# A change to a kernel

A Trainium2 kernel in raw Bass. Each change is traced through the code before it is run; then its result is given, and at the end why.

## The inputs

From the reference program:

~~~python
kernel_name = 'mk_adj_preln_d4_adj_r2_e82a8a'
~~~

The reference program's inputs, by name, type and shape:

~~~text
x: float32 [4096, 128]
adj: float32 [4096, 4096]
L0_gnn_weight: float32 [128, 128]
L0_gnn_bias: float32 [128]
L1_gnn_W: float32 [128, 128]
L1_gnn_b: float32 [128]
L2_gnn_W: float32 [128, 128]
L2_gnn_b: float32 [128]
L3_gnn_W: float32 [128, 256]
L3_gnn_b: float32 [128]
~~~

## The kernel

This version passes the check below. Parts that the changes do not touch are left out, as marked.

~~~python
import concourse.bass as bass
from concourse import mybir
from contextlib import ExitStack
import math
import numpy as np
P = 128
class Chain:
    def __init__(self, engine, semaphore, per_round):
        self.engine, self.semaphore, self.per_round = engine, semaphore, per_round
    def start(self, n):
        self.base, self.k = n * self.per_round, 0
    def step(self, instruction, apart=None):
        self.k += 1
        instruction.then_inc(self.semaphore, 1)
        self.engine.wait_ge(self.semaphore, self.base + self.k)
        if apart is not None:
            apart()
    def end(self):
        assert self.k == self.per_round, (self.k, self.per_round)
def gnn_program(nc, x, adj, adjT, weights, bias_rows, bias0_col, h1_rows, out):
    f32, u32 = mybir.dt.float32, mybir.dt.uint32
    ALU, ACT, AX = mybir.AluOpType, mybir.ActivationFunctionType, mybir.AxisListType
    N, D = x.shape
    NT = N // P
    W = 512
    T = W // P
    NB = N // W
    NSLOT = 4
    KPS = NT // NSLOT
    TOPK = 32
    LN_EPS = 1e-5
    MAXNORM = float(np.float32(1.0 - 0.004))
    ART_MAX = math.atanh(MAXNORM)
    ART_CLIP = float(np.float32(1.0 - 1e-7))
    TINY = 1e-15
    TINY2 = TINY * TINY
    SERIES_BELOW = 0.1
    LOWEST = -3.4028234663852886e38
# ... lines 39 to 42 left out
    with ExitStack() as ctx:
        def sb(name, shape, dt=f32):
            return ctx.enter_context(nc.sbuf_tensor(name, shape, dt))
        def sem(name):
            return ctx.enter_context(nc.semaphore(name))
        ring = sb("ring", [P, NSLOT, KPS, W])
        resid = sb("resid", [P, NT, D])
        xa = sb("xa", [P, NT, D])
# ... lines 51 to 79 left out
        ps = [ctx.enter_context(nc.psum_tensor(f"ps{b}", [P, W], f32)) for b in range(8)]
        BACK, HTP, WOUT, DOT = ps[2], ps[3], ps[4], ps[5]
# ... lines 82 to 84 left out
        slot_free = [sem(f"slot_free{s}") for s in range(NSLOT)]
        chain, bias_norm, bias_std, bias_tanh = sem("chain"), sem("bias_norm"), sem("bias_std"), sem("bias_tanh")
        hbc_ready, vcol_psum, vcol_ready = sem("hbc_ready"), sem("vcol_psum"), sem("vcol_ready")
        LN_KEYS = ("chain", "var", "std", "scale", "applied")
        ln = {k: sem(f"ln_{k}") for k in LN_KEYS}
        ln2 = {k: sem(f"ln2_{k}") for k in LN_KEYS}
        hTp_ready, hT_copied = sem("hTp_ready"), sem("hT_copied")
        wout_ready, wout_taken = sem("wout_ready"), sem("wout_taken")
        hnorm_done, mx_copied, mxnorm_done = sem("hnorm_done"), sem("mx_copied"), sem("mxnorm_done")
        mob = {k: (sem(f"mob_{k}_in"), sem(f"mob_{k}_out")) for k in ("norms", "ln_x", "tanh", "hn", "ln_h")}
        xa_scaled, xa_ready = sem("xa_scaled"), sem("xa_ready")
        acc_taken, back_ready, back_taken = sem("acc_taken"), sem("back_ready"), sem("back_taken")
        relu_ready = sem("relu_ready")
        p1_chain = sem("p1_chain")
        u_norms, u_std, vn_ready, vn_tanh = sem("u_norms"), sem("u_std"), sem("vn_ready"), sem("vn_tanh")
        x1_ready, hl_ready, hl_stored = sem("x1_ready"), sem("hl_ready"), sem("hl_stored")
        nat_in = [sem(f"nat_in{i}") for i in range(2)]
        top_chain, idx_ready = sem("top_chain"), sem("idx_ready")
        gathered = [sem(f"gathered{i}") for i in range(2)]
        gmax_ready, x2_ready = sem("gmax_ready"), sem("x2_ready")
        acc2_copied, y1_psum, y1_ready, xb_ready = sem("acc2_copied"), sem("y1_psum"), sem("y1_ready"), sem("xb_ready")
        silu_ready, x3_ready = sem("silu_ready"), sem("x3_ready")
        self_psum, self_ready, self_added = sem("self_psum"), sem("self_ready"), sem("self_added")
        h3_copied, out_ready, out_stored = sem("h3_copied"), sem("out_ready"), sem("out_stored")
        block = ctx.enter_context(nc.Block())
        def flat(ap):
            return ap.rearrange("p t c -> p (t c)")
        def blk(buf, b):
            return buf[:, b * T:(b + 1) * T, :] if isinstance(b, int) else buf[:, bass.ds(b * T, T), :]
        def tile(buf, t):
            return buf[:, t, :]
        def spread(row, count):
            return row.rearrange("p (o c) -> p o c", o=1).broadcast_to([P, count, D])
        def block_done(eng, product, b):
            eng.wait_ge(slot_free[NSLOT - 1], NB * product + b + 1)
        @block.sync
        def _(sp):
            sp.dma_start(resid[:, :, :], x_v).then_inc(x_in, 16)
            sp.dma_start(wt[:, :, :], weights.rearrange("w k c -> k w c")).then_inc(consts, 16)
            sp.dma_start(flat(bc[:, :, :]), bias_rows.partition_broadcast(P)).then_inc(consts, 16)
            sp.dma_start(b0c[:, :], bias0_col).then_inc(consts, 16)
            def load_blocks(product):
                with sp.Fori(0, NB) as b:
                    for s in range(NSLOT):
                        sp.wait_ge(slot_free[s], NB * product + b)
                        sp.dma_start(ring[:, s, :, :], adjT_slot[s][:, :, bass.ds(b * W, W)])\
                          .then_inc(slot_full[s], 16)
            load_blocks(0)
            with sp.Fori(0, NB) as r:
                for s in range(NSLOT):
                    sp.wait_ge(slot_free[s], NB + r)
                    sp.dma_start(ring[:, s, :, :].rearrange("p k i -> p (k i)"),
                                 adjT[bass.ds((r * NSLOT + s) * P, P), :]).then_inc(slot_full[s], 16)
            load_blocks(2)
            load_blocks(3)
        @block.tensor
        def _(pe):
            pe.wait_ge(id_ready, 1)
            pe.wait_ge(consts, 48)
            pe.wait_ge(hbc_ready, 1)
            nc.tensor.matmul(DOT[:, 8:9], wt[:, 1, :], hbc[:, :], start=True, stop=True).then_inc(vcol_psum, 1)
            pe.wait_ge(vcol_ready, 1)
            def transposes(dst, src, ready):
                for j in range(T):
                    last = nc.tensor.transpose(dst[:, j * P:(j + 1) * P], src(j), ident[:, :])
                last.then_inc(ready, 1)
            def weigh(dst, srcT, w, ready):
                for j in range(T):
                    last = nc.tensor.matmul(dst[:, j * P:(j + 1) * P], srcT[:, j * P:(j + 1) * P], wt[:, w, :],
                                            start=True, stop=True)
                if ready is not None:
                    last.then_inc(ready, 1)
            def h_transposed(n):
                pe.wait_ge(ln["applied"], n + 1)
                pe.wait_ge(hT_copied, n)
                transposes(HTP, lambda j: hblk[:, j, :], hTp_ready)
            with pe.Fori(0, NB) as g:
                h_transposed(g)
                pe.wait_ge(hT_copied, g + 1)
                pe.wait_ge(mx_copied, g)
                weigh(WOUT, hT, 0, None)
                for j in range(T):
                    last = nc.tensor.matmul(DOT[:, j:j + 1], hT[:, j * P:(j + 1) * P], vcol[:, :],
                                            start=True, stop=True)
                last.then_inc(wout_ready, 1)
            def product_block(b, bank, operand, product, operand_ready, steps, bank_waits):
                for s, v in bank_waits:
                    pe.wait_ge(s, v)
                for k in range(NT):
                    if k % KPS == 0:
                        pe.wait_ge(slot_full[k // KPS], 16 * (NB * product + b + 1))
                    if k % T == 0 and operand_ready is not None:
                        pe.wait_ge(operand_ready, k // T + 1)
                    last = nc.tensor.matmul(ps[bank][:, :], operand[:, k, :], ring[:, k // KPS, k % KPS, :],
                                            start=(k == 0), stop=(k == NT - 1))
                    if k % KPS == KPS - 1:
                        last.then_inc(slot_free[k // KPS], 1)
                    if k in steps:
                        steps[k]()
            def product_blocks(n0, product, operand, operand_ready, steps, bank_waits):
                product_block(0, 0, operand, product, operand_ready, {}, bank_waits)
                with pe.Fori(0, NB // 2 - 1) as i:
                    for d in (1, 2):
                        b = 2 * i + d
                        product_block(b, d % 2, operand, product, None, steps(b - 1), [(acc_taken, b + (n0 - 1))])
                product_block(NB - 1, 1, operand, product, None, steps(NB - 2), [(acc_taken, n0 + NB - 2)])
                for step in steps(NB - 1).values():
                    step()
            def u_back(b):
                pe.wait_ge(acc_taken, b + 1)
                pe.wait_ge(back_taken, b)
                transposes(BACK, lambda j: uT[:, 0, j * P:(j + 1) * P], back_ready)
            def h1_product(b):
                pe.wait_ge(hT_copied, NB + b + 1)
                pe.wait_ge(wout_taken, b)
                weigh(WOUT, hT, 2, wout_ready)
            def steps1(b):
                return {6: lambda: u_back(b), 20: lambda: h_transposed(b + NB), 26: lambda: h1_product(b)}
            pe.wait_ge(mx_copied, NB)
            product_blocks(0, 0, xa, xa_ready, steps1, [])
            pe.wait_ge(back_taken, NB)
            pe.wait_ge(hT_copied, 2 * NB)
            pe.wait_ge(wout_taken, NB)
            def product2(r, first, final):
                for s in range(NSLOT):
                    pe.wait_ge(ln2["applied"], r * NSLOT + s + 1)
                    pe.wait_ge(slot_full[s], 16 * (NB + r + 1))
                    for b in range(NB):
                        last = nc.tensor.matmul(ps[b][:, :], hk[:, s % 2, :], ring[:, s, b, :],
                                                start=(first and s == 0), stop=(final and s == NSLOT - 1))
                    last.then_inc(slot_free[s], 1)
            product2(0, True, False)
            with pe.Fori(1, NB - 1) as r:
                product2(r, False, False)
            product2(NB - 1, False, True)
            for b in range(NB):
                pe.wait_ge(acc2_copied, b + 1)
                weigh(ps[b], uT[:, b % 2, :], 3, y1_psum)
            def weigh_neighbours(n, w):
                pe.wait_ge(acc_taken, n + NB + 1)
                pe.wait_ge(wout_taken, n + NB)
                weigh(WOUT, uT[:, 0, :], w, wout_ready)
            def self_product(b):
                pe.wait_ge(hT_copied, 2 * NB + b + 1)
                pe.wait_ge(self_ready, b)
                weigh(BACK, hT, 4, self_psum)
            def steps3(b):
                return {6: lambda: weigh_neighbours(b, 3), 20: lambda: h_transposed(b + 2 * NB),
                        26: lambda: self_product(b)}
            product_blocks(NB, 2, xb, xb_ready, steps3, [(y1_ready, NB)])
            product_blocks(2 * NB, 3, xa, h3_copied, lambda b: {6: lambda: weigh_neighbours(b + NB, 5)},
                           [(acc_taken, 2 * NB - 1)])
        @block.scalar
        def _(act):
            act.wait_ge(bias_norm, 1)
# ... lines 240 to 242 left out
            def ln_std(n, s, width):
                act.wait_ge(s["var"], n + 1)
                nc.scalar.activation(lnv[:, 1, 0:width], lnv[:, 0, 0:width], ACT.Sqrt).then_inc(s["std"], 1)
                act.wait_ge(s["scale"], n + 1)
            def h_block(n, b):
                ln_std(n, ln, T)
                act.wait_ge(hTp_ready, n)
                for j in range(T):
                    last = nc.scalar.activation(hblk[:, j, :], tile(resid, b * T + j), ACT.Relu,
                                                bias=lnv[:, 3, j:j + 1], scale=lnv[:, 2, j:j + 1])
                last.then_inc(ln["applied"], 1)
            def hT_copy(n):
                act.wait_ge(hTp_ready, n + 1)
                nc.scalar.activation(hT[:, :], HTP[:, :], ACT.Copy).then_inc(hT_copied, 1)
            with act.Fori(0, NB) as g:
                act.wait_ge(hnorm_done, g)
                h_block(g, g)
                hT_copy(g)
                act.wait_ge(wout_ready, g + 1)
                nc.scalar.activation(flat(blk(xb, g)), WOUT[:, :], ACT.Copy)
                nc.scalar.activation(pn[:, 2, bass.ds(g * T, T)], DOT[:, 0:T], ACT.Copy).then_inc(mx_copied, 1)
            def function(key, dst, src, func):
                act.wait_ge(mob[key][0], 1)
                nc.scalar.activation(dst, src, func).then_inc(mob[key][1], 1)
# ... lines 267 to 270 left out
            function("ln_h", pv[:, 6:8, :], pv[:, 4:6, :], ACT.Ln)
            def acc_copy(product, b, bank):
                block_done(act, product, b)
                nc.scalar.activation(uT[:, 0, :], ps[bank][:, :], ACT.Copy).then_inc(acc_taken, 1)
            def after1(b, bank):
                act.wait_ge(back_ready, b)
                acc_copy(0, b, bank)
                act.wait_ge(back_ready, b + 1)
                act.wait_ge(x1_ready, b)
                nc.scalar.activation(flat(rblk[:, :, :]), BACK[:, :], ACT.Relu).then_inc(relu_ready, 1)
                for j in range(T):
                    last = nc.scalar.activation(sq_act[:, j, :], BACK[:, j * P:(j + 1) * P], ACT.Square,
                                                accum_out=nb2[:, 0, j:j + 1])
                last.then_inc(back_taken, 1)
                act.wait_ge(u_norms, b + 1)
                nc.scalar.activation(bv[:, 2:4, :], bv[:, 0:2, :], ACT.Sqrt).then_inc(u_std, 1)
                act.wait_ge(vn_ready, b + 1)
                nc.scalar.activation(bv[:, 7, :], bv[:, 6, :], ACT.Tanh).then_inc(vn_tanh, 1)
                h_block(b + NB, b)
                hT_copy(b + NB)
            with act.Fori(0, NB // 2) as i:
                after1(2 * i, 0)
                after1(2 * i + 1, 1)
            def nat_load(t, half):
                act.dma_start(nat[:, half, :], adj[bass.ds(t * P, P), :]).then_inc(nat_in[half], 16)
            def h2_tile(r, s):
                t = r * NSLOT + s
                ln_std(t, ln2, 1)
                if s >= 2:
                    act.wait_ge(slot_free[s - 2], NB + r + 1)
                else:
                    act.wait_ge(slot_free[s + 2], NB + r)
                nc.scalar.activation(hk[:, s % 2, :], tile(resid, t), ACT.Relu, bias=lnv[:, 3, 0:1],
                                     scale=lnv[:, 2, 0:1]).then_inc(ln2["applied"], 1)
            act.dma_start(nat[:, 0, :], adj[0:P, :]).then_inc(nat_in[0], 16)
            act.dma_start(nat[:, 1, :], adj[P:2 * P, :]).then_inc(nat_in[1], 16)
            with act.Fori(0, NB - 1) as r:
                for s in range(NSLOT):
                    act.wait_ge(idx_ready, r * NSLOT + s + 1)
                    nat_load(r * NSLOT + s + 2, s % 2)
                    h2_tile(r, s)
            for s in range(NSLOT):
                if s < 2:
                    act.wait_ge(idx_ready, NT - NSLOT + s + 1)
                    act.dma_start(nat[:, s, :], adj[(NT - 2 + s) * P:(NT - 1 + s) * P, :]).then_inc(nat_in[s], 16)
                h2_tile(NB - 1, s)
            def silu1(b):
                act.wait_ge(y1_ready, b + 1)
                nc.scalar.activation(blk(xb, b), (yblk, rblk)[b % 2][:, :, :], ACT.Silu).then_inc(xb_ready, 1)
            block_done(act, 1, NB - 1)
            for b in range(NB):
# ... lines 322 to 327 left out
            def after3(b, bank):
                act.wait_ge(wout_ready, 2 * NB + b)
                acc_copy(2, b, bank)
                act.wait_ge(wout_taken, b + NB + 1)
                nc.scalar.activation(rblk[:, :, :], yblk[:, :, :], ACT.Silu).then_inc(silu_ready, 1)
                act.wait_ge(h3_copied, b)
                h_block(b + 2 * NB, b)
                hT_copy(b + 2 * NB)
            act.wait_ge(y1_psum, NB)
# ... lines 337 to 344 left out
        def _(dve):
            V = nc.vector
# ... lines 347 to 349 left out
            def row_norm2(acc, a, j=0):
                return V.scalar_tensor_tensor(out=sq_dve[:, j, :], in0=a, scalar=1.0, in1=a,
                                              op0=ALU.mult, op1=ALU.mult, accum_out=acc)
            dve.wait_ge(consts, 48)
            go(row_norm2(bsc[:, 0:1], bc[:, 0, :]))
            V.tensor_scalar(bsc[:, 1:2], bsc[:, 0:1], TINY2, None, ALU.max).then_inc(bias_norm, 1)
            dve.wait_ge(bias_std, 1)
            V.tensor_scalar(bsc[:, 3:4], bsc[:, 2:3], TINY, None, ALU.max).then_inc(bias_std, 1)
            dve.wait_ge(bias_std, 2)
            go(V.reciprocal(bsc[:, 5:6], bsc[:, 3:4]))
            dve.wait_ge(bias_tanh, 1)
            go(V.scalar_tensor_tensor(out=bsc[:, 6:7], in0=bsc[:, 4:5], scalar=MAXNORM, in1=bsc[:, 5:6],
                                      op0=ALU.min, op1=ALU.mult))
            V.tensor_scalar(hbc[:, :], b0c[:, :], bsc[:, 6:7], None, ALU.mult).then_inc(hbc_ready, 1)
            go(V.tensor_scalar(hb[:, :], bc[:, 0, :], bsc[:, 6:7], None, ALU.mult))
            go(row_norm2(bsc[:, 7:8], hb[:, :]))
            dve.wait_ge(vcol_psum, 1)
            V.tensor_copy(vcol[:, :], DOT[:, 8:9]).then_inc(vcol_ready, 1)
            def apart():
                dve.sem_inc(spare_dve, 1)
            ln_chain = {id(s): Chain(dve, s["chain"], 3) for s in (ln, ln2)}
            def ln_stats(n, s, src):
                c, width = ln_chain[id(s)], len(src)
                c.start(n)
                apart()
                for j, a in enumerate(src):
                    last = V.bn_stats(stats[:, j, :], a)
                c.step(last, apart)
                for j in range(width):
                    last = V.bn_aggr(mv[:, j, :], stats[:, j, :])
                c.step(last)
                dve.wait_ge(s["applied"], n)
                V.tensor_scalar(lnv[:, 0, 0:width], mv[:, 0:width, 1], LN_EPS, None, ALU.add).then_inc(s["var"], 1)
                dve.wait_ge(s["std"], n + 1)
                c.step(V.reciprocal(lnv[:, 2, 0:width], lnv[:, 1, 0:width]))
                V.scalar_tensor_tensor(out=lnv[:, 3, 0:width], in0=mv[:, 0:width, 0], scalar=-1.0,
                                       in1=lnv[:, 2, 0:width], op0=ALU.mult, op1=ALU.mult).then_inc(s["scale"], 1)
                c.end()
            def resid_tiles(b):
                return [tile(resid, b * T + j) for j in range(T)]
            def h0_norms(g, before):
                dve.wait_ge(ln["applied"], g + 1)
                dve.wait_ge(mxnorm_done, before)
                for j in range(T):
                    last = row_norm2(pn[:, 0, bass.ds(g * T + j, 1)], hblk[:, j, :], j)
                last.then_inc(hnorm_done, 1)
            def mx_norms(g, before):
                dve.wait_ge(mx_copied, g + 1)
                dve.wait_ge(hnorm_done, before)
                dve.wait_ge(mxnorm_done, g)
                for j in range(T):
                    last = row_norm2(pn[:, 1, bass.ds(g * T + j, 1)], tile(xb, g * T + j), j)
                last.then_inc(mxnorm_done, 1)
            dve.wait_ge(x_in, 16)
            ln_stats(0, ln, resid_tiles(0))
# ... lines 405 to 407 left out
                h0_norms(g, g - 1)
                mx_norms(g - 1, g + 1)
            mx_norms(NB - 1, NB)
            dve.wait_ge(hnorm_done, NB)
            dve.wait_ge(mxnorm_done, NB)
            def col(i):
                return pv[:, i, :]
            def ts(dst, a, s1, op1, s2=None, op2=None):
                go(V.tensor_scalar(dst, a, s1, s2, op1, op2) if op2 is not None else
                   V.tensor_scalar(dst, a, s1, None, op1))
            def stt(dst, a, s, b, op1, op2):
                go(V.scalar_tensor_tensor(out=dst, in0=a, scalar=s, in1=b, op0=op1, op1=op2))
            def tt(dst, a, b, op):
                go(V.tensor_tensor(dst, a, b, op))
# ... lines 422 to 440 left out
            xn, mxn, ratio, s1, q, xy = col(8), col(9), col(10), col(11), pn[:, 1, :], col(14)
            V.tensor_scalar(pv[:, 0:2, :], pn[:, 0:2, :], TINY2, None, ALU.max).then_inc(mob["norms"][0], 1)
            dve.wait_ge(mob["norms"][1], 1)
            ts(pv[:, 8:10, :], pv[:, 2:4, :], TINY, ALU.max)
# ... lines 445 to 467 left out
            stt(col(16), col(17), hb2, col(16), ALU.mult, ALU.add)
            V.tensor_scalar(col(0), col(16), TINY2, None, ALU.max).then_inc(mob["hn"][0], 1)
            dve.wait_ge(mob["hn"][1], 1)
            ts(xn, col(1), TINY, ALU.max)
# ... lines 472 to 474 left out
            with dve.Fori(0, NB) as g:
# ... lines 476 to 480 left out
                for j in range(T):
                    last = V.scalar_tensor_tensor(out=tile(xa, g * T + j), in0=hb[:, :],
                                                  scalar=beta[:, bass.ds(g * T + j, 1)], in1=tile(xb, g * T + j),
                                                  op0=ALU.mult, op1=ALU.add)
                last.then_inc(xa_ready, 1)
            c1 = Chain(dve, p1_chain, 8)
            def after1(b):
                c1.start(b)
                un, rn, inv, delta, vn, th = (bv[:, i, :] for i in (2, 3, 4, 5, 6, 7))
                dve.wait_ge(relu_ready, b + 1)
                for j in range(T):
                    last = row_norm2(nb2[:, 1, j:j + 1], rblk[:, j, :], j)
                c1.step(last)
                dve.wait_ge(back_taken, b + 1)
                V.tensor_scalar(bv[:, 0:2, :], nb2[:, :, :], TINY2, None, ALU.max).then_inc(u_norms, 1)
                dve.wait_ge(u_std, b + 1)
                c1.step(V.tensor_scalar(un, un, TINY, None, ALU.max))
                c1.step(V.reciprocal(inv, un))
                c1.step(V.scalar_tensor_tensor(out=delta, in0=un, scalar=ART_MAX, in1=inv, op0=ALU.min, op1=ALU.mult))
                c1.step(V.tensor_tensor(vn, delta, rn, ALU.mult))
                V.tensor_scalar(vn, vn, TINY, None, ALU.max).then_inc(vn_ready, 1)
                dve.wait_ge(vn_ready, b + 1)
                c1.step(V.reciprocal(inv, vn))
                c1.step(V.tensor_tensor(inv, inv, delta, ALU.mult))
                dve.wait_ge(vn_tanh, b + 1)
                c1.step(V.scalar_tensor_tensor(out=inv, in0=th, scalar=MAXNORM, in1=inv, op0=ALU.min, op1=ALU.mult))
                for j in range(T):
                    last = V.scalar_tensor_tensor(out=tile(resid, b * T + j), in0=rblk[:, j, :], scalar=inv[:, j:j + 1],
                                                  in1=tile(resid, b * T + j), op0=ALU.mult, op1=ALU.add)
                last.then_inc(x1_ready, 1)
                dve.wait_ge(x1_ready, b + 1)
                ln_stats(b + NB, ln, resid_tiles(b))
                dve.wait_ge(wout_ready, b + NB + 1)
                dve.wait_ge(hl_stored, 16 * b)
                V.tensor_tensor(yblk[:, :, :], WOUT[:, :].rearrange("p (t c) -> p t c", c=D), spread(bc[:, 1, :], T),
                                ALU.add).then_inc(wout_taken, 1)
                c1.end()
            with dve.Fori(0, NB) as b:
                after1(b)
            ct = Chain(dve, top_chain, TOPK // 8 * 2 + (TOPK // 8 - 1))
            def search(i, half):
                t = 2 * i + half
                ct.start(t)
                dve.wait_ge(nat_in[half], 16 * (i + 1))
                if not isinstance(i, int) or i:
                    dve.wait_ge(gathered[half], 16 * TOPK * i)
                row = nat[:, half, :]
                apart()
                for r in range(TOPK // 8):
                    eight = slice(8 * r, 8 * r + 8)
                    ct.step(V.max(topv[:, eight], row), apart)
                    ct.step(V.max_index(topi[:, half, eight], topv[:, eight], row), apart)
                    if r < TOPK // 8 - 1:
                        ct.step(V.match_replace(row, topv[:, eight], row, LOWEST), apart)
                dve.sem_inc(idx_ready, 1)
                ct.end()
            def use_gathered(i, half):
                t = 2 * i + half
                dve.wait_ge(gathered[half], 16 * TOPK * (i + 1))
                V.tensor_reduce(gmax[:, :], gath[:, half, :].rearrange("p (s c) -> p c s", c=D), axis=AX.X,
                                op=ALU.max).then_inc(gmax_ready, 1)
                dve.wait_ge(gmax_ready, t + 1)
                V.tensor_tensor(tile(resid, t), tile(resid, t), gmax[:, :], ALU.add).then_inc(x2_ready, 1)
                dve.wait_ge(x2_ready, t + 1)
                ln_stats(t, ln2, [tile(resid, t)])
            search(0, 0)
            with dve.Fori(0, NT // 2 - 1) as i:
                search(i, 1)
                use_gathered(i, 0)
# ... lines 550 to 554 left out
            for b in range(NB):
                dve.wait_ge(y1_psum, b + 1)
                if b >= 2:
                    dve.wait_ge(xb_ready, b - 1)
                V.tensor_tensor((yblk, rblk)[b % 2][:, :, :], ps[b][:, :].rearrange("p (t c) -> p t c", c=D),
                                spread(bc[:, 2, :], T), ALU.add).then_inc(y1_ready, 1)
            def after3(b):
                dve.wait_ge(wout_ready, b + 2 * NB + 1)
                dve.wait_ge(self_added, b)
                V.tensor_tensor(yblk[:, :, :], WOUT[:, :].rearrange("p (t c) -> p t c", c=D), spread(bc[:, 2, :], T),
                                ALU.add).then_inc(wout_taken, 1)
                dve.wait_ge(silu_ready, b + 1)
                V.tensor_tensor(blk(resid, b), blk(resid, b), rblk[:, :, :], ALU.add).then_inc(x3_ready, 1)
                dve.wait_ge(x3_ready, b + 1)
                ln_stats(b + 2 * NB, ln, resid_tiles(b))
                dve.wait_ge(self_psum, b + 1)
                V.tensor_tensor(yblk[:, :, :], BACK[:, :].rearrange("p (t c) -> p t c", c=D), spread(bc[:, 3, :], T),
                                ALU.add).then_inc(self_ready, 1)
                dve.wait_ge(self_ready, b + 1)
                V.tensor_tensor(blk(resid, b), blk(resid, b), yblk[:, :, :], ALU.add).then_inc(self_added, 1)
            dve.wait_ge(xb_ready, NB)
            with dve.Fori(0, NB) as b:
                after3(b)
            dve.wait_ge(self_added, NB)
            with dve.Fori(0, NB) as b:
                dve.wait_ge(wout_ready, b + 3 * NB + 1)
                V.tensor_tensor(blk(xb, b), WOUT[:, :].rearrange("p (t c) -> p t c", c=D), blk(resid, b),
                                ALU.add).then_inc(wout_taken, 1)
        @block.gpsimd
        def _(pool):
            nc.gpsimd.memset(ident[:, :], 0.0).then_inc(id_zero, 1)
            pool.wait_ge(id_zero, 1)
            nc.gpsimd.affine_select(out=ident[:, :], in_=ident[:, :], compare_op=ALU.not_equal, fill=1.0, base=0,
                                    pattern=[[-1, P]], channel_multiplier=1).then_inc(id_ready, 1)
            with pool.Fori(0, NB) as b:
                pool.wait_ge(wout_taken, b + 1)
                pool.dma_start(h1_v[:, bass.ds(b * T, T), :], yblk[:, :, :]).then_inc(hl_stored, 16)
            pool.wait_ge(hl_stored, 16 * NB)
            with pool.Fori(0, NT // 2) as i:
                for half in range(2):
                    pool.wait_ge(idx_ready, 2 * i + half + 1)
                    pool.wait_ge(x2_ready, 2 * i)
                    pool.sem_inc(spare_pool, 1)
                    for k in range(TOPK):
                        pool.indirect_dma_start(gath[:, half, k * D:(k + 1) * D], None, h1_rows,
                                                bass.IndirectOffsetOnAxis(ap=topi[:, half, k:k + 1], axis=0))\
                            .then_inc(gathered[half], 16)
            with pool.Fori(0, NB) as b:
                pool.wait_ge(ln["applied"], b + 2 * NB + 1)
                nc.gpsimd.tensor_copy(blk(xa, b), hblk[:, :, :]).then_inc(h3_copied, 1)
            with pool.Fori(0, NB) as b:
                pool.wait_ge(wout_taken, b + 2 * NB + 1)
                pool.dma_start(out_v[:, bass.ds(b * T, T), :], blk(xb, b)).then_inc(out_stored, 16)
            pool.wait_ge(out_stored, 16 * NB)
def kernel(x, adj, L0_gnn_weight, L0_gnn_bias, L1_gnn_W, L1_gnn_b, L2_gnn_W, L2_gnn_b, L3_gnn_W, L3_gnn_b):
    import concourse.bacc as _bacc
    from concourse.bass_utils import run_bass_kernel_spmd as _run
    x, adj, w0, w1, w2, w3 = (np.asarray(a) for a in (x, adj, L0_gnn_weight, L1_gnn_W, L2_gnn_W, L3_gnn_W))
    D = x.shape[1]
    arrays = {
        "x": np.ascontiguousarray(x),
        "adj": np.ascontiguousarray(adj),
        "adjT": np.ascontiguousarray(adj.T),
        "weights": np.stack([w0.T, w0, w1.T, w2, w3[:, :D].T, w3[:, D:].T]),
        "bias_rows": np.concatenate([np.asarray(b) for b in (L0_gnn_bias, L1_gnn_b, L2_gnn_b, L3_gnn_b)]),
        "bias0_col": np.ascontiguousarray(np.asarray(L0_gnn_bias).reshape(D, 1)),
    }
    nc = _bacc.Bacc("TRN2", target_bir_lowering=False, num_devices=1)
    args = [nc.dram_tensor(n, a.shape, mybir.dt.from_np(a.dtype), kind="ExternalInput").ap() for n, a in arrays.items()]
    h1_rows = nc.dram_tensor("h1_rows", x.shape, mybir.dt.float32, kind="Internal").ap()
    out = nc.dram_tensor("out", x.shape, mybir.dt.float32, kind="ExternalOutput").ap()
    gnn_program(nc, *args, h1_rows, out)
    return _run(nc, [arrays], core_ids=[0]).results[0]["out"]
~~~

## The check

Each version is built for the chip and then run in the instruction-level simulator with its race detector on. The run must end, and the outputs must be finite and agree with the reference within bounds. A version can fail by a data race, a semaphore race, a deadlock, NaN or inf, wrong values, a read of memory that it has not written, or a refusal by the build. The simulator fills memory that was never written with NaN and refuses most reads of bytes that still belong to an earlier tile.

## Change 1, to the kernel above

~~~diff
--- before.py
+++ after.py
@@ -97,7 +97,7 @@
         relu_ready = sem("relu_ready")
         p1_chain = sem("p1_chain")
         u_norms, u_std, vn_ready, vn_tanh = sem("u_norms"), sem("u_std"), sem("vn_ready"), sem("vn_tanh")
-        x1_ready, hl_ready, hl_stored = sem("x1_ready"), sem("hl_ready"), sem("hl_stored")
+        x1_ready, hl_copied, hl_stored = sem("x1_ready"), sem("hl_copied"), sem("hl_stored")
         nat_in = [sem(f"nat_in{i}") for i in range(2)]
         top_chain, idx_ready = sem("top_chain"), sem("idx_ready")
         gathered = [sem(f"gathered{i}") for i in range(2)]
@@ -106,6 +106,9 @@
         silu_ready, x3_ready = sem("silu_ready"), sem("x3_ready")
         self_psum, self_ready, self_added = sem("self_psum"), sem("self_ready"), sem("self_added")
         h3_copied, out_ready, out_stored = sem("h3_copied"), sem("out_ready"), sem("out_stored")
+        credited = [*slot_free, hT_copied, mx_copied, acc_taken, back_taken, wout_taken, self_ready, hTp_ready,
+                    hnorm_done, mxnorm_done, back_ready, x1_ready, h3_copied, ln["applied"], ln2["applied"],
+                    hl_copied, x2_ready, self_added, idx_ready]
         block = ctx.enter_context(nc.Block())
         def flat(ap):
             return ap.rearrange("p t c -> p (t c)")
@@ -116,7 +119,7 @@
         def spread(row, count):
             return row.rearrange("p (o c) -> p o c", o=1).broadcast_to([P, count, D])
         def block_done(eng, product, b):
-            eng.wait_ge(slot_free[NSLOT - 1], NB * product + b + 1)
+            eng.wait_ge(slot_free[NSLOT - 1], 1 + NB * product + b + 1)
         @block.sync
         def _(sp):
             sp.dma_start(resid[:, :, :], x_v).then_inc(x_in, 16)
@@ -126,13 +129,13 @@
             def load_blocks(product):
                 with sp.Fori(0, NB) as b:
                     for s in range(NSLOT):
-                        sp.wait_ge(slot_free[s], NB * product + b)
+                        sp.wait_ge(slot_free[s], 1 + NB * product + b)
                         sp.dma_start(ring[:, s, :, :], adjT_slot[s][:, :, bass.ds(b * W, W)])\
                           .then_inc(slot_full[s], 16)
             load_blocks(0)
             with sp.Fori(0, NB) as r:
                 for s in range(NSLOT):
-                    sp.wait_ge(slot_free[s], NB + r)
+                    sp.wait_ge(slot_free[s], 1 + NB + r)
                     sp.dma_start(ring[:, s, :, :].rearrange("p k i -> p (k i)"),
                                  adjT[bass.ds((r * NSLOT + s) * P, P), :]).then_inc(slot_full[s], 16)
             load_blocks(2)
@@ -155,13 +158,13 @@
                 if ready is not None:
                     last.then_inc(ready, 1)
             def h_transposed(n):
-                pe.wait_ge(ln["applied"], n + 1)
-                pe.wait_ge(hT_copied, n)
+                pe.wait_ge(ln["applied"], 1 + n + 1)
+                pe.wait_ge(hT_copied, 1 + n)
                 transposes(HTP, lambda j: hblk[:, j, :], hTp_ready)
             with pe.Fori(0, NB) as g:
                 h_transposed(g)
-                pe.wait_ge(hT_copied, g + 1)
-                pe.wait_ge(mx_copied, g)
+                pe.wait_ge(hT_copied, 1 + g + 1)
+                pe.wait_ge(mx_copied, 1 + g)
                 weigh(WOUT, hT, 0, None)
                 for j in range(T):
                     last = nc.tensor.matmul(DOT[:, j:j + 1], hT[:, j * P:(j + 1) * P], vcol[:, :],
@@ -186,28 +189,28 @@
                 with pe.Fori(0, NB // 2 - 1) as i:
                     for d in (1, 2):
                         b = 2 * i + d
-                        product_block(b, d % 2, operand, product, None, steps(b - 1), [(acc_taken, b + (n0 - 1))])
-                product_block(NB - 1, 1, operand, product, None, steps(NB - 2), [(acc_taken, n0 + NB - 2)])
+                        product_block(b, d % 2, operand, product, None, steps(b - 1), [(acc_taken, b + n0)])
+                product_block(NB - 1, 1, operand, product, None, steps(NB - 2), [(acc_taken, n0 + NB - 1)])
                 for step in steps(NB - 1).values():
                     step()
             def u_back(b):
-                pe.wait_ge(acc_taken, b + 1)
-                pe.wait_ge(back_taken, b)
+                pe.wait_ge(acc_taken, 1 + b + 1)
+                pe.wait_ge(back_taken, 1 + b)
                 transposes(BACK, lambda j: uT[:, 0, j * P:(j + 1) * P], back_ready)
             def h1_product(b):
-                pe.wait_ge(hT_copied, NB + b + 1)
-                pe.wait_ge(wout_taken, b)
+                pe.wait_ge(hT_copied, 1 + NB + b + 1)
+                pe.wait_ge(wout_taken, 1 + b)
                 weigh(WOUT, hT, 2, wout_ready)
             def steps1(b):
                 return {6: lambda: u_back(b), 20: lambda: h_transposed(b + NB), 26: lambda: h1_product(b)}
-            pe.wait_ge(mx_copied, NB)
+            pe.wait_ge(mx_copied, 1 + NB)
             product_blocks(0, 0, xa, xa_ready, steps1, [])
-            pe.wait_ge(back_taken, NB)
-            pe.wait_ge(hT_copied, 2 * NB)
-            pe.wait_ge(wout_taken, NB)
+            pe.wait_ge(back_taken, 1 + NB)
+            pe.wait_ge(hT_copied, 1 + 2 * NB)
+            pe.wait_ge(wout_taken, 1 + NB)
             def product2(r, first, final):
                 for s in range(NSLOT):
-                    pe.wait_ge(ln2["applied"], r * NSLOT + s + 1)
+                    pe.wait_ge(ln2["applied"], 1 + r * NSLOT + s + 1)
                     pe.wait_ge(slot_full[s], 16 * (NB + r + 1))
                     for b in range(NB):
                         last = nc.tensor.matmul(ps[b][:, :], hk[:, s % 2, :], ring[:, s, b, :],
@@ -221,19 +224,19 @@
                 pe.wait_ge(acc2_copied, b + 1)
                 weigh(ps[b], uT[:, b % 2, :], 3, y1_psum)
             def weigh_neighbours(n, w):
-                pe.wait_ge(acc_taken, n + NB + 1)
-                pe.wait_ge(wout_taken, n + NB)
+                pe.wait_ge(acc_taken, 1 + n + NB + 1)
+                pe.wait_ge(wout_taken, 1 + n + NB)
                 weigh(WOUT, uT[:, 0, :], w, wout_ready)
             def self_product(b):
-                pe.wait_ge(hT_copied, 2 * NB + b + 1)
-                pe.wait_ge(self_ready, b)
+                pe.wait_ge(hT_copied, 1 + 2 * NB + b + 1)
+                pe.wait_ge(self_ready, 1 + b)
                 weigh(BACK, hT, 4, self_psum)
             def steps3(b):
                 return {6: lambda: weigh_neighbours(b, 3), 20: lambda: h_transposed(b + 2 * NB),
                         26: lambda: self_product(b)}
             product_blocks(NB, 2, xb, xb_ready, steps3, [(y1_ready, NB)])
             product_blocks(2 * NB, 3, xa, h3_copied, lambda b: {6: lambda: weigh_neighbours(b + NB, 5)},
-                           [(acc_taken, 2 * NB - 1)])
+                           [(acc_taken, 2 * NB)])
         @block.scalar
         def _(act):
             act.wait_ge(bias_norm, 1)
@@ -246,16 +249,16 @@
                 act.wait_ge(s["scale"], n + 1)
             def h_block(n, b):
                 ln_std(n, ln, T)
-                act.wait_ge(hTp_ready, n)
+                act.wait_ge(hTp_ready, 1 + n)
                 for j in range(T):
                     last = nc.scalar.activation(hblk[:, j, :], tile(resid, b * T + j), ACT.Relu,
                                                 bias=lnv[:, 3, j:j + 1], scale=lnv[:, 2, j:j + 1])
                 last.then_inc(ln["applied"], 1)
             def hT_copy(n):
-                act.wait_ge(hTp_ready, n + 1)
+                act.wait_ge(hTp_ready, 1 + n + 1)
                 nc.scalar.activation(hT[:, :], HTP[:, :], ACT.Copy).then_inc(hT_copied, 1)
             with act.Fori(0, NB) as g:
-                act.wait_ge(hnorm_done, g)
+                act.wait_ge(hnorm_done, 1 + g)
                 h_block(g, g)
                 hT_copy(g)
                 act.wait_ge(wout_ready, g + 1)
@@ -273,10 +276,10 @@
                 block_done(act, product, b)
                 nc.scalar.activation(uT[:, 0, :], ps[bank][:, :], ACT.Copy).then_inc(acc_taken, 1)
             def after1(b, bank):
-                act.wait_ge(back_ready, b)
+                act.wait_ge(back_ready, 1 + b)
                 acc_copy(0, b, bank)
-                act.wait_ge(back_ready, b + 1)
-                act.wait_ge(x1_ready, b)
+                act.wait_ge(back_ready, 1 + b + 1)
+                act.wait_ge(x1_ready, 1 + b)
                 nc.scalar.activation(flat(rblk[:, :, :]), BACK[:, :], ACT.Relu).then_inc(relu_ready, 1)
                 for j in range(T):
                     last = nc.scalar.activation(sq_act[:, j, :], BACK[:, j * P:(j + 1) * P], ACT.Square,
@@ -297,21 +300,21 @@
                 t = r * NSLOT + s
                 ln_std(t, ln2, 1)
                 if s >= 2:
-                    act.wait_ge(slot_free[s - 2], NB + r + 1)
+                    act.wait_ge(slot_free[s - 2], 1 + NB + r + 1)
                 else:
-                    act.wait_ge(slot_free[s + 2], NB + r)
+                    act.wait_ge(slot_free[s + 2], 1 + NB + r)
                 nc.scalar.activation(hk[:, s % 2, :], tile(resid, t), ACT.Relu, bias=lnv[:, 3, 0:1],
                                      scale=lnv[:, 2, 0:1]).then_inc(ln2["applied"], 1)
             act.dma_start(nat[:, 0, :], adj[0:P, :]).then_inc(nat_in[0], 16)
             act.dma_start(nat[:, 1, :], adj[P:2 * P, :]).then_inc(nat_in[1], 16)
             with act.Fori(0, NB - 1) as r:
                 for s in range(NSLOT):
-                    act.wait_ge(idx_ready, r * NSLOT + s + 1)
+                    act.wait_ge(idx_ready, 1 + r * NSLOT + s + 1)
                     nat_load(r * NSLOT + s + 2, s % 2)
                     h2_tile(r, s)
             for s in range(NSLOT):
                 if s < 2:
-                    act.wait_ge(idx_ready, NT - NSLOT + s + 1)
+                    act.wait_ge(idx_ready, 1 + NT - NSLOT + s + 1)
                     act.dma_start(nat[:, s, :], adj[(NT - 2 + s) * P:(NT - 1 + s) * P, :]).then_inc(nat_in[s], 16)
                 h2_tile(NB - 1, s)
             def silu1(b):
@@ -328,9 +331,9 @@
             def after3(b, bank):
                 act.wait_ge(wout_ready, 2 * NB + b)
                 acc_copy(2, b, bank)
-                act.wait_ge(wout_taken, b + NB + 1)
+                act.wait_ge(wout_taken, 1 + b + NB + 1)
                 nc.scalar.activation(rblk[:, :, :], yblk[:, :, :], ACT.Silu).then_inc(silu_ready, 1)
-                act.wait_ge(h3_copied, b)
+                act.wait_ge(h3_copied, 1 + b)
                 h_block(b + 2 * NB, b)
                 hT_copy(b + 2 * NB)
             act.wait_ge(y1_psum, NB)
@@ -378,7 +381,7 @@
                 for j in range(width):
                     last = V.bn_aggr(mv[:, j, :], stats[:, j, :])
                 c.step(last)
-                dve.wait_ge(s["applied"], n)
+                dve.wait_ge(s["applied"], 1 + n)
                 V.tensor_scalar(lnv[:, 0, 0:width], mv[:, 0:width, 1], LN_EPS, None, ALU.add).then_inc(s["var"], 1)
                 dve.wait_ge(s["std"], n + 1)
                 c.step(V.reciprocal(lnv[:, 2, 0:width], lnv[:, 1, 0:width]))
@@ -388,15 +391,15 @@
             def resid_tiles(b):
                 return [tile(resid, b * T + j) for j in range(T)]
             def h0_norms(g, before):
-                dve.wait_ge(ln["applied"], g + 1)
-                dve.wait_ge(mxnorm_done, before)
+                dve.wait_ge(ln["applied"], 1 + g + 1)
+                dve.wait_ge(mxnorm_done, 1 + before)
                 for j in range(T):
                     last = row_norm2(pn[:, 0, bass.ds(g * T + j, 1)], hblk[:, j, :], j)
                 last.then_inc(hnorm_done, 1)
             def mx_norms(g, before):
-                dve.wait_ge(mx_copied, g + 1)
-                dve.wait_ge(hnorm_done, before)
-                dve.wait_ge(mxnorm_done, g)
+                dve.wait_ge(mx_copied, 1 + g + 1)
+                dve.wait_ge(hnorm_done, 1 + before)
+                dve.wait_ge(mxnorm_done, 1 + g)
                 for j in range(T):
                     last = row_norm2(pn[:, 1, bass.ds(g * T + j, 1)], tile(xb, g * T + j), j)
                 last.then_inc(mxnorm_done, 1)
@@ -408,8 +411,8 @@
                 h0_norms(g, g - 1)
                 mx_norms(g - 1, g + 1)
             mx_norms(NB - 1, NB)
-            dve.wait_ge(hnorm_done, NB)
-            dve.wait_ge(mxnorm_done, NB)
+            dve.wait_ge(hnorm_done, 1 + NB)
+            dve.wait_ge(mxnorm_done, 1 + NB)
             def col(i):
                 return pv[:, i, :]
             def ts(dst, a, s1, op1, s2=None, op2=None):
@@ -491,7 +494,7 @@
                 for j in range(T):
                     last = row_norm2(nb2[:, 1, j:j + 1], rblk[:, j, :], j)
                 c1.step(last)
-                dve.wait_ge(back_taken, b + 1)
+                dve.wait_ge(back_taken, 1 + b + 1)
                 V.tensor_scalar(bv[:, 0:2, :], nb2[:, :, :], TINY2, None, ALU.max).then_inc(u_norms, 1)
                 dve.wait_ge(u_std, b + 1)
                 c1.step(V.tensor_scalar(un, un, TINY, None, ALU.max))
@@ -508,10 +511,10 @@
                     last = V.scalar_tensor_tensor(out=tile(resid, b * T + j), in0=rblk[:, j, :], scalar=inv[:, j:j + 1],
                                                   in1=tile(resid, b * T + j), op0=ALU.mult, op1=ALU.add)
                 last.then_inc(x1_ready, 1)
-                dve.wait_ge(x1_ready, b + 1)
+                dve.wait_ge(x1_ready, 1 + b + 1)
                 ln_stats(b + NB, ln, resid_tiles(b))
                 dve.wait_ge(wout_ready, b + NB + 1)
-                dve.wait_ge(hl_stored, 16 * b)
+                dve.wait_ge(hl_copied, 1 + b)
                 V.tensor_tensor(yblk[:, :, :], WOUT[:, :].rearrange("p (t c) -> p t c", c=D), spread(bc[:, 1, :], T),
                                 ALU.add).then_inc(wout_taken, 1)
                 c1.end()
@@ -522,8 +525,6 @@
                 t = 2 * i + half
                 ct.start(t)
                 dve.wait_ge(nat_in[half], 16 * (i + 1))
-                if not isinstance(i, int) or i:
-                    dve.wait_ge(gathered[half], 16 * TOPK * i)
                 row = nat[:, half, :]
                 apart()
                 for r in range(TOPK // 8):
@@ -541,7 +542,7 @@
                                 op=ALU.max).then_inc(gmax_ready, 1)
                 dve.wait_ge(gmax_ready, t + 1)
                 V.tensor_tensor(tile(resid, t), tile(resid, t), gmax[:, :], ALU.add).then_inc(x2_ready, 1)
-                dve.wait_ge(x2_ready, t + 1)
+                dve.wait_ge(x2_ready, 1 + t + 1)
                 ln_stats(t, ln2, [tile(resid, t)])
             search(0, 0)
             with dve.Fori(0, NT // 2 - 1) as i:
@@ -560,7 +561,7 @@
                                 spread(bc[:, 2, :], T), ALU.add).then_inc(y1_ready, 1)
             def after3(b):
                 dve.wait_ge(wout_ready, b + 2 * NB + 1)
-                dve.wait_ge(self_added, b)
+                dve.wait_ge(self_added, 1 + b)
                 V.tensor_tensor(yblk[:, :, :], WOUT[:, :].rearrange("p (t c) -> p t c", c=D), spread(bc[:, 2, :], T),
                                 ALU.add).then_inc(wout_taken, 1)
                 dve.wait_ge(silu_ready, b + 1)
@@ -570,40 +571,44 @@
                 dve.wait_ge(self_psum, b + 1)
                 V.tensor_tensor(yblk[:, :, :], BACK[:, :].rearrange("p (t c) -> p t c", c=D), spread(bc[:, 3, :], T),
                                 ALU.add).then_inc(self_ready, 1)
-                dve.wait_ge(self_ready, b + 1)
+                dve.wait_ge(self_ready, 1 + b + 1)
                 V.tensor_tensor(blk(resid, b), blk(resid, b), yblk[:, :, :], ALU.add).then_inc(self_added, 1)
             dve.wait_ge(xb_ready, NB)
             with dve.Fori(0, NB) as b:
                 after3(b)
-            dve.wait_ge(self_added, NB)
+            dve.wait_ge(self_added, 1 + NB)
             with dve.Fori(0, NB) as b:
                 dve.wait_ge(wout_ready, b + 3 * NB + 1)
                 V.tensor_tensor(blk(xb, b), WOUT[:, :].rearrange("p (t c) -> p t c", c=D), blk(resid, b),
                                 ALU.add).then_inc(wout_taken, 1)
         @block.gpsimd
         def _(pool):
+            for s in credited:
+                pool.sem_inc(s, 1)
             nc.gpsimd.memset(ident[:, :], 0.0).then_inc(id_zero, 1)
             pool.wait_ge(id_zero, 1)
             nc.gpsimd.affine_select(out=ident[:, :], in_=ident[:, :], compare_op=ALU.not_equal, fill=1.0, base=0,
                                     pattern=[[-1, P]], channel_multiplier=1).then_inc(id_ready, 1)
             with pool.Fori(0, NB) as b:
-                pool.wait_ge(wout_taken, b + 1)
+                pool.wait_ge(wout_taken, 1 + b + 1)
                 pool.dma_start(h1_v[:, bass.ds(b * T, T), :], yblk[:, :, :]).then_inc(hl_stored, 16)
+                pool.wait_ge(hl_stored, 16 * (b + 1))
+                pool.sem_inc(hl_copied, 1)
             pool.wait_ge(hl_stored, 16 * NB)
             with pool.Fori(0, NT // 2) as i:
                 for half in range(2):
-                    pool.wait_ge(idx_ready, 2 * i + half + 1)
-                    pool.wait_ge(x2_ready, 2 * i)
+                    pool.wait_ge(idx_ready, 1 + 2 * i + half + 1)
+                    pool.wait_ge(x2_ready, 1 + 2 * i)
                     pool.sem_inc(spare_pool, 1)
                     for k in range(TOPK):
                         pool.indirect_dma_start(gath[:, half, k * D:(k + 1) * D], None, h1_rows,
                                                 bass.IndirectOffsetOnAxis(ap=topi[:, half, k:k + 1], axis=0))\
                             .then_inc(gathered[half], 16)
             with pool.Fori(0, NB) as b:
-                pool.wait_ge(ln["applied"], b + 2 * NB + 1)
+                pool.wait_ge(ln["applied"], 1 + b + 2 * NB + 1)
                 nc.gpsimd.tensor_copy(blk(xa, b), hblk[:, :, :]).then_inc(h3_copied, 1)
             with pool.Fori(0, NB) as b:
-                pool.wait_ge(wout_taken, b + 2 * NB + 1)
+                pool.wait_ge(wout_taken, 1 + b + 2 * NB + 1)
                 pool.dma_start(out_v[:, bass.ds(b * T, T), :], blk(xb, b)).then_inc(out_stored, 16)
             pool.wait_ge(out_stored, 16 * NB)
 def kernel(x, adj, L0_gnn_weight, L0_gnn_bias, L1_gnn_W, L1_gnn_b, L2_gnn_W, L2_gnn_b, L3_gnn_W, L3_gnn_b):
~~~

### Trace

**Step 1. The hunks, in the diff's order.**
- `hl_ready` is renamed `hl_copied`. A list `credited` names 23 semaphores: four `slot_free`, `hT_copied`, `mx_copied`, `acc_taken`, `back_taken`, `wout_taken`, `self_ready`, `hTp_ready`, `hnorm_done`, `mxnorm_done`, `back_ready`, `x1_ready`, `h3_copied`, both `applied`, `hl_copied`, `x2_ready`, `self_added`, `idx_ready`.
- `block_done`, `load_blocks` and the product-1 loads: `slot_free` thresholds rise by one.
- PE: thresholds on `applied`, `hT_copied`, `mx_copied`, `acc_taken`, `back_taken`, `wout_taken`, `self_ready` rise by one.
- ACT: `hTp_ready`, `hnorm_done`, `back_ready`, `x1_ready`, `slot_free`, `idx_ready`, `wout_taken`, `h3_copied` rise by one.
- DVE: `applied`, `mxnorm_done`, `mx_copied`, `hnorm_done`, `back_taken`, `x1_ready`, `x2_ready`, `self_added`, `self_ready` rise by one. The `yblk` guard moves from `hl_stored` to `hl_copied`. `search` loses its `gathered` wait.
- Pool: one `sem_inc` per credited semaphore at the start; a wait and a `sem_inc(hl_copied, 1)` after each h1 store; its own thresholds rise by one.

**Step 2. Sizes.** `product2` uses `ps[b]` for `b in range(NB)`, and step 26 must fall inside `range(NT)`. The list `ps` has 8 banks and T = 4. With NB = 8, NT = 32 and KPS = 8, everything agrees (`ring[:, s, b, :]` also needs b < KPS). These numbers are used below.

**Step 3. Can an increment overtake its credit?** Pool issues all credits before the memset, and `id_ready` comes after them. PE begins with `pe.wait_ge(id_ready, 1)`, so every PE increment follows every credit.

Before PE takes part, DVE runs `ln_stats(0, ...)`, which waits `applied >= 1 + 0`, met only by the credit because ACT's first `applied` increment needs `var` from after that wait. ACT then waits `hnorm_done >= 1` and `hTp_ready >= 1`; the DVE and PE increments on those both need ACT's first `h_block`. So each of these first-trip thresholds of 1 has only the credit to meet it. The semaphore-race suspicion does not survive this.

**Step 4. Do the ordinary rings keep their counts?** `slot_free[s]`: the first load waits 1 (credit), the load for b = 1 waits 2 (credit plus one PE release), the last of product 3 waits 1 + 24 + 7 = 32, which is the credit plus 31 releases. Correct.

`acc_taken`: block b of product 0 now waits `b + n0` with n0 = 0. Block 1 waits 1, formerly 0; block 7 waits 7, formerly 6. The start of product 3 waits 16, formerly 15. Each rises by one. Correct.

**Step 5. `hl_copied`.** DVE at b = 0 waits 1, the credit. At b = 1 it waits 2, which needs Pool's `sem_inc` after `hl_stored >= 16`. That is the full count, and the Trainium skill's DMA page says only the full 16 per transfer means the data has landed. At b = 7 the wait is 8: seven stores done. `yblk` stays protected, and Pool's store b needs only `wout_taken >= b + 2`, so no cycle arises.

**Step 6. The removed `gathered` wait.** It kept `topi[:, half]` from being rewritten while gathers still read the indices. In the printed loop, `search(i, 1)` is followed by `use_gathered(i, 0)`, which waits `gathered[0] >= 512*(i + 1)`. A later `search(i + 1, 0)` on the same DVE queue would need exactly 512*(i + 1), so it is covered. For half 1 the matching call lies in the left-out lines 550 to 554; its place is not guessed at.

**Step 7. Are any waits on credited semaphores left unraised?** A semaphore also travels as an argument. `LN` waits use `s["applied"]`, raised. `bank_waits` carry `acc_taken` (raised) and `y1_ready` (not credited). `operand_ready` receives `xa_ready`, `xb_ready` and, in the last call, `h3_copied`:

`product_blocks(2 * NB, 3, xa, h3_copied, ...)`

Inside `product_block` the line is still
`pe.wait_ge(operand_ready, k // T + 1)`.

`h3_copied` is in `credited`, so this one threshold is now one short. The value is 1 before Pool copies anything.

**Step 8. Does another wait cover the shortfall?** In product 3, block 0, k = 0 waits 1 (the credit alone), k = 4 waits 2 (one copy), k = 28 waits 8: credit plus the copies of blocks 0 to 6. The matmuls k = 28 to 31 read `xa[:, 28:32, :]`, which Pool's eighth copy writes: `nc.gpsimd.tensor_copy(blk(xa, b), hblk[:, :, :]).then_inc(h3_copied, 1)` with b = 7.

Earlier blocks have indirect cover. Before product 3, PE ran `self_product(7)`, waiting `hT_copied >= 1 + 16 + 8 = 25`. ACT makes that copy after `h_block(23, 7)`, behind `h3_copied >= 1 + 7`, meaning copies 0 to 6. So blocks 0 to 6 are ordered before PE.

Block 7 is not covered that way. Pool's copy 7 waits `applied >= 1 + 7 + 16 + 1 = 25`, the same increment that PE's `h_transposed(23)` awaits. Pool and PE then run side by side. After that point PE waits on `hT_copied`, `self_ready`, `acc_taken`, `wout_taken`, `slot_full` and `h3_copied >= 8`. `self_ready` comes from DVE, `acc_taken` from ACT, and `slot_full` from loads released by PE; in the printed code none of them follows copy 7. `wout_taken >= 1 + 7 + 8` is a DVE count from earlier work.

**Step 9. What the race means.** Pool's write and PE's read of `xa` tiles 28 to 31 touch the same SBUF bytes with no semaphore edge. The architecture page of the Trainium skill says engines run in parallel and synchronise only through semaphores. By time the copy may well finish during the 28 preceding matmuls, so the values could still be right; a detector of unordered accesses does not depend on that. The old bytes of those tiles are the finite product-0 operand, so NaN is not expected.

**Step 10. Remaining places.** Pool's `x2_ready >= 1 + 2*i` and `idx_ready >= 2 + 2*i + half` are consistent with their credits. `after3` on both engines is consistent. The left-out parts cannot add the missing edge for k = 28, since PE's program is printed whole and ACT's only relevant tail runs after PE's product-3 block 0.

**Step 11. Weighing.** No deadlock or early semaphore race was found. The one fault is the unraised `operand_ready` threshold for `h3_copied`, present on every schedule as an unordered write and read of `xa` block 7. The forecast is that the detector reports a data race there; stale values would be a secondary effect that timing may hide.

Verdict before the run: it fails with a data race (chance of passing: 4 in 100).

### Result

The version failed with a data race.

~~~text
RaceCondition: Single-core race (core 0)
READ(xa) without proper synchronization with prior op WRITE(xa) which is Pool instruction #1047, but this READ is only synchronized with Pool instructions through #1046.
Prior Instruction I-2919 :  PL TensorCopy out=[dt.float32@xa_set:R[Pool_tmp_2926][[4096, 128], [1, 512]]] in=[dt.float32@hblk_set:[[512, 128], [1, 512]]]  update:S[h3_copied]++1
Current Instruction I-973 :  PE Matmult wait:S[h3_copied]>=8 out=[dt.float32@ps0_set:[[512, 128], [1, 512]]] in=[dt.float32@ring_set+14336:[[16384, 128], [1, 512]], dt.float32@xa_set+3584:[[4096, 128], [1, 128]]] start_tensor_calc=False stop_tensor_calc=False tile_size=(128, 128) tile_position=(0, 0) 
~~~

## Trying a fix

Steps 7 and 8 found this fault. The message's `PE Matmult` waits `h3_copied>=8`: credit plus seven copies, through Pool #1046; #1047 is the copy of block 7, and offset 3584 is 28 * 128. Only `h3_copied`, not `xa_ready` or `xb_ready`, needs one more in the shared wait.

~~~diff
--- before.py
+++ after.py
@@ -178,5 +178,5 @@
                         pe.wait_ge(slot_full[k // KPS], 16 * (NB * product + b + 1))
                     if k % T == 0 and operand_ready is not None:
-                        pe.wait_ge(operand_ready, k // T + 1)
+                        pe.wait_ge(operand_ready, k // T + (2 if operand_ready is h3_copied else 1))
                     last = nc.tensor.matmul(ps[bank][:, :], operand[:, k, :], ring[:, k // KPS, k % KPS, :],
                                             start=(k == 0), stop=(k == NT - 1))
~~~

Product 3 now waits for 2 at k = 0 and 9 at k = 28, the credit plus all eight copies. Pool's copies depend on `applied` up to 25, reached before product 3 starts, so no cycle arises. Products 0 and 2 keep their thresholds, and later blocks inherit block 0's order. The remaining risk is a missed credited wait in a left-out line that acts after this point, such as ACT's tail. Chance of passing: 93 in 100.

The patched version passed the check.

The check passed, which confirms the threshold as the fault (the patched version was not run on a chip). The patch cures it: block 0 of product 3 now waits for all eight copies, with no order beyond that of the kernel before the change. It gives up no overlap and no credit, only the shared line's indifference to which semaphore it is handed. The printed code shows no other wait on a credited semaphore left unraised.

## Why change 1 failed

A wait orders a reader only after the increments that its threshold needs, so an initial credit must be added to every threshold on that semaphore that is to count the same increments as before. The rule comes from the code. Before the change `h3_copied` started at 0, so the same line counted every copy. The Trainium skill's architecture page says engines synchronise only through semaphores, so a chip could read stale `xa`, although timing may often hide it (not run).

The trace in hindsight. The forecast was right, and Steps 7 and 8 decided it: they found the threshold reached through `operand_ready` and showed that no other wait covers the last block.

Step 1 is false in "names 23 semaphores": four `slot_free`, seven more on that line, seven on the next with the two `applied`, and four last make 22. Nothing later used it.

Step 3 is false in "Before PE takes part": DVE waits `vcol_psum` ≥ 1, which PE's first matmul raises, before it reaches `ln_stats(0, ...)`. That matmul follows `id_ready`, so the credits come earlier still and the step's conclusion holds.

Step 8 misplaces `wout_taken >= 1 + 7 + 8`: it belongs to `weigh_neighbours(7, 3)`, which PE runs before `h_transposed(23)`, not after it. It gives no edge from copy 7 either way.

Step 10 leans on left-out ACT lines for "ACT's only relevant tail"; the result settles that they give no such edge. Step 6's half 1 also rested on left-out lines; the patched version keeps that removal, so the check accepts it.

To carry over. When a semaphore is given an initial credit, find every wait on it, including those reached through a function argument, and raise each one whose order is still needed; a wait line shared by several semaphores needs all of them credited alike, or a threshold that tells them apart.
